# A change to a kernel

A Trainium2 kernel in raw Bass. Each change is traced through the code before it is run; then its result is given, and at the end why.

## The inputs

From the reference program:

~~~python
kernel_name = 'mk_dlrm_tower_d1_rec_r8_2fca9b'
~~~

The reference program's inputs, by name, type and shape:

~~~text
dense_ctx: float32 [512, 16]
ids: int32 [512, 32]
tbl_0: float32 [12500, 256]
tbl_1: float32 [1000, 256]
tbl_2: float32 [1000, 256]
tbl_3: float32 [1250, 256]
tbl_4: float32 [12500, 256]
tbl_5: float32 [12500, 256]
tbl_6: float32 [12500, 256]
tbl_7: float32 [1000, 256]
tbl_8: float32 [12500, 256]
tbl_9: float32 [1000, 256]
tbl_10: float32 [1250, 256]
tbl_11: float32 [1250, 256]
tbl_12: float32 [1000, 256]
tbl_13: float32 [1250, 256]
tbl_14: float32 [1000, 256]
tbl_15: float32 [1000, 256]
tbl_16: float32 [12500, 256]
tbl_17: float32 [1250, 256]
tbl_18: float32 [12500, 256]
tbl_19: float32 [1250, 256]
tbl_20: float32 [12500, 256]
tbl_21: float32 [1250, 256]
tbl_22: float32 [1250, 256]
tbl_23: float32 [1000, 256]
tbl_24: float32 [1000, 256]
tbl_25: float32 [1250, 256]
tbl_26: float32 [1250, 256]
tbl_27: float32 [1250, 256]
tbl_28: float32 [1250, 256]
tbl_29: float32 [1250, 256]
tbl_30: float32 [1000, 256]
tbl_31: float32 [1000, 256]
W_top1: float32 [512, 512]
b_top1: float32 [512]
W_top2: float32 [512, 256]
b_top2: float32 [256]
W_top3: float32 [256, 1]
~~~

## The kernel

This version passes the check below. Parts that the changes do not touch are left out, as marked.

~~~python
from contextlib import ExitStack
import concourse.bass as bass
from concourse import mybir
F32 = mybir.dt.float32
I32 = mybir.dt.int32
U8 = mybir.dt.uint8
ALU = mybir.AluOpType
ACT = mybir.ActivationFunctionType
P = 128
FIELDS = 32
QUADS = P // FIELDS
BATCH = 512
DIM = 256
CHUNKS = DIM // P
GROUPS = BATCH // QUADS
SLOTS = FIELDS // QUADS
H1 = 512
H2 = 256
N1 = H1 // P
N2 = H2 // P
DENSE = 16
ROW_BYTES = DIM * 4
BLOCK = 128
BLOCKS = BATCH // BLOCK
BLOCK_GROUPS = BLOCK // QUADS
HOTS = (0, 4, 4, 2)
HOT = max(HOTS)
HOT_CHUNKS = 8
HOT_BATCH = BATCH - BLOCK
UNIT = tuple((l, b) for b in range(BLOCKS - 1) for l in range(HOT - HOTS[b + 1], HOT))
UNITS = len(UNIT)
UNIT_STEPS = HOT_CHUNKS * CHUNKS
MASKS = 3
COLD = tuple(FIELDS - hot for hot in HOTS)
OWN = tuple(QUADS * cold for cold in COLD)
BLOCK_FETCHES = tuple(BLOCK_GROUPS - hot for hot in HOTS)
FIRST_FETCH = tuple(sum(BLOCK_FETCHES[:b]) for b in range(BLOCKS))
FETCHES = sum(BLOCK_FETCHES)
PAIRS = FETCHES // 2
RING = 10
PARTS = tuple((BLOCK_GROUPS * b + first, BLOCK_GROUPS * b + end) for b in range(BLOCKS)
              for first, end in (((0, 16), (16, 32)) if b < BLOCKS - 2 else
                                 ((0, 16), (16, 24), (24, 32)) if b < BLOCKS - 1 else
                                 ((0, 8), (8, 16), (16, 24), (24, 32))))
SET = 32
SETS = BLOCK // SET
FIRST_SET = len(PARTS) - SETS
HALF = FIELDS // 2
FOURS = HALF // QUADS
PACKED = FOURS + 1
ALONE = ((3, 15, 0), (2, 11, 60))
MOVED = ((1, 7, 20, 0), (0, 3, 24, 1))
DENSE_ALONE = 104
MOVES = len(ALONE) + len(MOVED)
SINGLE = (43, 83, 109)
SP_ROWS = 320
ACT_ROWS = P * len(SINGLE) - SP_ROWS
ACT_ROW_PAIRS = range(10, 42)
LOAD = 32
GATHERED = tuple(n for n in range(FETCHES) if n not in SINGLE)
FIRST_IDLE_PASSES = (26, 36)
WIDE = H2 // QUADS
TAIL = H2 + WIDE
SETS_AT = {52: ("h1", 0), 53: ("turn", 0), 54: ("h2", 0), 55: ("h1", 1), 56: ("turn", 1), 57: ("h2", 1)}
def block_of(fetch):
    return max(b for b in range(BLOCKS) if fetch >= FIRST_FETCH[b])
def group_of(fetch):
    b = block_of(fetch)
    return BLOCK_GROUPS * b + fetch - FIRST_FETCH[b]
def groups_by(pair):
    fetch = 2 * pair + 2
    return group_of(fetch) if fetch < FETCHES else GROUPS
def last_pair(b):
    return (FIRST_FETCH[b] + BLOCK_FETCHES[b]) // 2 - 1
def dots_by_pair():
    at = {}
    for part, (_, end) in enumerate(PARTS[:-1]):
        ready = next(pair for pair in range(PAIRS) if groups_by(pair) >= end)
        if part >= FIRST_SET:
            first, pieces = ready + 1, ((0, 4), (4, 8))
        elif end == BLOCK_GROUPS * (BLOCKS - 1):
            first, pieces = ready + 2, ((0, 8),)
        elif end == BLOCK_GROUPS * (BLOCKS - 1) - 8:
            first, pieces = ready + 2, ((0, 4), (4, 8))
        else:
            first, pieces = ready + 2, ((0, 2), (2, 4), (4, 6), (6, 8))
        for i, piece in enumerate(pieces):
            at.setdefault(first + i, []).append((part, piece))
    return at
DOTS_AT = dots_by_pair()
MOVE_AT = {**{20 + n: ((0, n),) for n in range(MOVES)}, **{34 + n: ((1, n),) for n in range(MOVES)},
           45: ((2, 0), (2, 1)), 46: ((2, 2), (2, 3))}
def mlp_stages():
    at = {}
    for n in range(2 * N1):
        at.setdefault(26 + n, []).append(("h1", 0, n // 2, n % 2, 2))
    for m in range(N2):
        at.setdefault(35 + m, []).append(("h2", 0, m))
    at.setdefault(38, []).append(("y", 0))
    for n in range(N1):
        at.setdefault(40 + n, []).append(("h1", 1, n // 2, n % 2, 2))
    for m in range(2, N1):
        at.setdefault(42 + m, []).append(("h1", 1, m, 0, 1))
    for m in range(N2):
        at.setdefault(47, []).append(("h2", 1, m))
    at.setdefault(48, []).append(("y", 1))
    for m in range(N1):
        at.setdefault(48 + m, []).append(("h1", 2, m, 0, 1))
    for m in range(N2):
        at.setdefault(53, []).append(("h2", 2, m))
    at.setdefault(54, []).append(("y", 2))
    return at
MLP_AT = mlp_stages()
def lookups_by_pair():
    at = {}
    pair = 1
    for unit in range(UNITS):
        first = 0
        for steps in (5, 5, 6) if unit in (0, 1, 2, 7) else (3, 3, 3, 3, 4) if unit > 7 else (4, 4, 4, 4):
            at[pair] = (unit, first, first + steps)
            first += steps
            pair += 1
    return at
LOOKUP_AT = lookups_by_pair()
UNIT_END = {unit: pair for pair, (unit, _, end) in LOOKUP_AT.items() if end == UNIT_STEPS}
FIRST_USE = {l: min(n for n, (table, _) in enumerate(UNIT) if table == l) for l, _ in UNIT}
UNIT_START = {unit: pair for pair, (unit, first, _) in LOOKUP_AT.items() if first == 0}
TAIL_AT = 17
LOAD_AT = {TAIL_AT: ("tail",), 1: ("table", 1, 0), 2: ("table", 1, 1), 4: ("table", 2, 0), 5: ("table", 2, 1), 6: ("ids", 1),
           7: ("table", 3, 0), 8: ("table", 3, 1), 9: ("ids", 2),
           **{10 + n: ("w1_packed", n) for n in range(PACKED)}, 16: ("w2",),
           **{24 + n: ("w1", n) for n in range(SLOTS)}}
def tower_kernel(nc, ids, single_ids, hot_ids, hot_tables, tables, dense, w1, w1_packed, w2, vectors, tail, y):
    with ExitStack() as ctx:
        def sb(name, shape, dt=F32):
            return ctx.enter_context(nc.sbuf_tensor(name, shape, dt))
        def psum(name, shape):
            return ctx.enter_context(nc.psum_tensor(name, shape, F32))
        def sem(name):
            return ctx.enter_context(nc.semaphore(name))
        ids_sb = sb("ids_sb", [P, 2, FETCHES], I32)
        idx = sb("idx", [P, FETCHES], I32)
        ident = sb("ident", [P, P])
        rows = sb("rows", [P, RING, DIM])
        single_sb = sb("single_sb", [1, 2, SP_ROWS + ACT_ROWS], I32)
        row_at = sb("row_at", [1, SP_ROWS + ACT_ROWS], I32)
        single_rows = sb("single_rows", [P, len(SINGLE), DIM])
        hot_ids_sb = sb("hot_ids_sb", [P, BLOCKS - 1, HOT, BLOCK], I32)
        hot_number_i = sb("hot_number_i", [P, HOT_CHUNKS], I32)
        hot_number = sb("hot_number", [P, HOT_CHUNKS])
        hot_sb = sb("hot_sb", [P, HOT, HOT_CHUNKS, DIM])
        mask = sb("mask", [P, MASKS, HOT_CHUNKS, BLOCK])
        hot_xt = sb("hot_xt", [P, CHUNKS, HOT_BATCH, HOT])
        xt = sb("xt", [P, 2, CHUNKS, 2, QUADS, FIELDS])
        last_xt = sb("last_xt", [P, BLOCKS - 1, CHUNKS, HOT, QUADS, FIELDS])
        z = sb("z", [P, SLOTS, BATCH])
        z_alone = sb("z_alone", [P, BATCH - BLOCK])
        w1_sb = sb("w1_sb", [P, SLOTS, H1])
        w1_packed_sb = sb("w1_packed_sb", [P, PACKED, H1])
        w2_sb = sb("w2_sb", [P, N1, H2])
        vec_sb = sb("vec_sb", [P, N1 + 2 * N2])
        h1 = sb("h1", [P, N1, BLOCK])
        tail_sb = sb("tail_sb", [P, TAIL])
        set_sums = sb("set_sums", [P, SETS, P])
# ... lines 165 to 168 left out
        adder = sb("adder", [P, SET])
        h2 = sb("h2", [P, N2, BLOCK])
        y_row = sb("y_row", [1, BATCH])
        single_u8 = single_rows[:].bitcast(U8)
        tables_u8 = tables.rearrange("r d -> (r d)").bitcast(U8)
        b1 = vec_sb[:, 0:N1]
        b2 = vec_sb[:, N1:N1 + N2]
        w3 = vec_sb[:, N1 + N2:N1 + 2 * N2]
        b2_row = tail_sb[:, 0:H2]
        w3_wide = tail_sb[:, H2:TAIL]
        xt_ps = psum("xt_ps", [P, 2, CHUNKS, 2, P])
        gram_ps = psum("gram_ps", [P, 3, 16, FIELDS])
        hot_ps = psum("hot_ps", [P, 4, BLOCK])
        act_ps = psum("act_ps", [P, 4, BLOCK])
        dve_ps = psum("dve_ps", [P, 4, BLOCK])
        h1_ps = [act_ps[:, 0, :], dve_ps[:, 0, :], act_ps[:, 1, :], dve_ps[:, 1, :]]
        h2_ps = [act_ps[:, 2, :], dve_ps[:, 2, :]]
        y_ps = dve_ps[0:1, 3, :]
        last_ps = [xt_ps[:, PAIRS % 2, 0, 0, :], hot_ps[:, 0, :]]
        last_shared_ps = [xt_ps[:, PAIRS % 2, 0:1, 0:1, OWN[-1]:P], hot_ps[:, 0:1, OWN[-1]:P].unsqueeze(1)]
        last_banks = [gram_ps[:, n].rearrange("p a b -> p (a b)")[:, 0:P]
                      for n in ((len(PARTS) - 2) % 3, (len(PARTS) - 3) % 3)]
        set_sum_ps = [hot_ps[:, 2, :]] * (SETS - 1) + [last_banks[0]]
        set_turned_ps = [hot_ps[:, 3, :]] * (SETS - 1) + [last_banks[1]]
        set_h2_ps = [act_ps[:, 3, 0:WIDE]] * (SETS - 1) + [dve_ps[:, 0, 0:WIDE]]
        set_y_ps = [xt_ps[0:1, n // (SETS - 1), 0, 0, SET * n:SET * (n + 1)] for n in range(SETS)]
        ids_loaded = sem("ids_loaded")
        single_loaded = sem("single_loaded")
        hot_ids_loaded = [sem(f"hot_ids_loaded_{n}") for n in range(BLOCKS - 1)]
        hot_loaded = [[sem(f"hot_loaded_{l}_{n}") for n in range(2)] for l in range(HOT)]
        dense_loaded = sem("dense_loaded")
        w1_loaded = sem("w1_loaded")
        w1_packed_loaded = sem("w1_packed_loaded")
        z_zeroed = sem("z_zeroed")
        dense_alone_loaded = sem("dense_alone_loaded")
        moved = [sem(f"moved_{b}") for b in range(BLOCKS - 1)]
        w2_loaded = sem("w2_loaded")
        vec_loaded = sem("vec_loaded")
# ... lines 207 to 216 left out
        rows_landed = [sem(f"rows_landed_{n}") for n in range(RING)]
        single_landed = [sem(f"single_landed_{n}") for n in range(len(SINGLE))]
        transposed = sem("transposed")
        xt_ready = sem("xt_ready")
        xt_last_dve = sem("xt_last_dve")
        xt_last_act = sem("xt_last_act")
        hot_placed = sem("hot_placed")
        hot_placed_last = sem("hot_placed_last")
# ... lines 225 to 247 left out
        z_by_quad = z[:].rearrange("p s (g q) -> p q g s", q=QUADS)
        def copy_dots(copy, quads, part, piece):
            first, end = PARTS[part]
            for q, jq in [(q, jq) for q in quads for jq in range(QUADS)][piece[0]:piece[1]]:
                if first < BLOCK_GROUPS * (BLOCKS - 1):
                    last = copy(
                        z_by_quad[FIELDS * jq:FIELDS * (jq + 1), q, first:end, :].rearrange(
                            "p g (h s) -> p g h s", s=FOURS),
                        gram_ps[FIELDS * q:FIELDS * (q + 1), part % 3, 0:end - first, :].rearrange(
                            "p g (h j s) -> p j g h s", j=QUADS, s=FOURS)[:, jq])
                    continue
                lo = 1 if jq == 0 else 0
                last = copy(
                    z_by_quad[FIELDS * jq:FIELDS * (jq + 1), q, first:end, lo:SLOTS],
                    gram_ps[FIELDS * q:FIELDS * (q + 1), part % 3, 0:end - first, SLOTS * jq + lo:SLOTS * (jq + 1)])
            return last
        def copy_own(copy, pair, places):
            bank = pair % 2
            if block_of(2 * pair) == 0:
                return copy(xt[:, bank, :, places].rearrange("p k l q f -> p (k l q f)"),
                            xt_ps[:, bank, :, places].rearrange("p k l r -> p (k l r)"))
            b = block_of(2 * pair)
            return copy(xt[:, bank, :, places].rearrange("p k l q f -> p (k l) q f")[:, :, :, 0:COLD[b]],
                        xt_ps[:, bank, :, places, 0:OWN[b]].rearrange("p k l (q f) -> p (k l) q f", q=QUADS))
        def copy_shared(copy, fetch, ps, chunks, count):
            b = block_of(fetch)
            field = fetch - FIRST_FETCH[b]
            to = last_xt[:, b - 1, chunks, 0:HOTS[b]].rearrange("p k g q f -> p k (g q) f")
            return copy(to[:, :, :, field:field + count].rearrange("p k s f -> p k f s"), ps)
        def place_hot(copy, pair):
            s = QUADS * group_of(2 * pair) - BLOCK
            b = block_of(2 * pair)
            return copy(xt[:, pair % 2].rearrange("p k l q f -> p k (l q) f")[:, :, :, COLD[b]:FIELDS],
                        hot_xt[:, :, s:s + 2 * QUADS, HOT - HOTS[b]:HOT])
        def place_hot_last(copy, b):
            s = BLOCK * b - QUADS * HOTS[b]
            return copy(last_xt[:, b - 1, :, 0:HOTS[b]].rearrange("p k g q f -> p k (g q) f")[:, :, :, COLD[b]:FIELDS],
                        hot_xt[:, :, s:s + QUADS * HOTS[b], HOT - HOTS[b]:HOT])
        def fetch_rows(engine, kind, lo, hi):
            _, starts = nc.values_load_multi_w_load_instructions(
                row_at[:, lo:hi], engines=[kind], min_val=0, max_val=(tables.shape[0] - 1) * ROW_BYTES,
                skip_runtime_bounds_check_because="each DMA checks its own address against the table's end")
            for n, start in enumerate(starts):
                at, p = divmod(lo + n, P)
                yield engine.dma_start(single_u8[p:p + 1, at, :], tables_u8[bass.ds(start, ROW_BYTES)]
                                       ).then_inc(single_landed[at], 16)
        block = ctx.enter_context(nc.Block())
        @block.sync
        def _(sp):
            sp.dma_start(ids_sb[:], ids).then_inc(ids_loaded, 16)
            sp.dma_start(single_sb[:], single_ids).then_inc(single_loaded, 16)
            sp.wait_ge(row_at_ready, 1)
            for lo in range(0, SP_ROWS, LOAD):
                for _ in fetch_rows(sp, mybir.EngineType.SP, lo, min(lo + LOAD, SP_ROWS)):
                    pass
            sp.wait_ge(y_copied, BLOCKS + 1)
            sp.dma_start(y.rearrange("b o -> o b"), y_row[:]).then_inc(y_stored, 16)
            sp.wait_ge(y_stored, 16)
        @block.gpsimd
        def _(pool):
            nc.gpsimd.iota(hot_number_i[:], pattern=[[1, HOT_CHUNKS]], base=0,
                           channel_multiplier=HOT_CHUNKS).then_inc(numbered, 1)
            nc.gpsimd.memset(ident[:], 0.0).then_inc(ident_zeroed, 1)
            pool.wait_ge(ident_zeroed, 1)
            nc.gpsimd.affine_select(out=ident[:], in_=ident[:], compare_op=ALU.not_equal, fill=1.0,
                                    base=0, pattern=[[-1, P]], channel_multiplier=1).then_inc(ident_ready, 1)
            pool.wait_ge(idx_ready, 1)
            for n, fetch in enumerate(GATHERED):
                if n == RING:
                    pool.wait_ge(idx_ready, 2)
                if n >= RING:
                    pool.wait_ge(transposed, GATHERED[n - RING] + 1)
                pool.indirect_dma_start(rows[:, n % RING, :], None, tables,
                                        bass.IndirectOffsetOnAxis(idx[:, fetch:fetch + 1], 0)
                                        ).then_inc(rows_landed[n % RING], 16)
        @block.tensor
        def _(pe):
            def fetched(fetch):
                if fetch in SINGLE:
                    n = SINGLE.index(fetch)
                    pe.wait_ge(single_landed[n], 16 * P)
                    return single_rows[:, n, :]
                n = GATHERED.index(fetch)
                pe.wait_ge(rows_landed[n % RING], 16 * (n // RING + 1))
                return rows[:, n % RING, :]
            def transpose_fetch(fetch):
                x = fetched(fetch)
                for k in range(CHUNKS):
                    last = nc.tensor.transpose(xt_ps[:, fetch // 2 % 2, k, fetch % 2, :], x[:, P * k:P * (k + 1)],
                                               ident[:])
                last.then_inc(transposed, 1)
            def gram_group(g, group_xt):
                part = max(n for n in range(len(PARTS)) if g >= PARTS[n][0])
                at = g - PARTS[part][0]
                if at == 0 and part >= 3:
                    pe.wait_ge(z_dve, part - 2)
                    pe.wait_ge(z_act, part - 2)
                for k in range(CHUNKS):
                    for q in range(QUADS):
                        x = group_xt[:, k, q, :]
                        last = nc.tensor.matmul(gram_ps[FIELDS * q:FIELDS * (q + 1), part % 3, at, :],
                                                x, x, start=(k == 0), stop=(k == CHUNKS - 1))
                last.then_inc(gram_done, 1)
            def gram_fetch(fetch):
                gram_group(group_of(fetch), xt[:, fetch // 2 % 2, :, fetch % 2])
            def gram_last(b):
                pe.wait_ge(hot_placed_last, b)
                for n in range(HOTS[b]):
                    gram_group(BLOCK_GROUPS * (b + 1) - HOTS[b] + n, last_xt[:, b - 1, :, n])
            def wait_placed(pair):
                if block_of(2 * pair) > 0:
                    pe.wait_ge(hot_placed, pair - last_pair(0))
            def gram_pair(pair):
                pe.wait_ge(xt_ready, pair + 1)
                wait_placed(pair)
                for place in range(2):
                    gram_fetch(2 * pair + place)
                b = block_of(2 * pair)
                if b and pair == last_pair(b):
                    gram_last(b)
            def look_up(unit, first, end):
                l, b = UNIT[unit]
                for step in range(first, end):
                    k, c = divmod(step, HOT_CHUNKS)
                    if step == 0:
                        pe.wait_ge(mask_ready, unit + 1)
                        if unit:
                            pe.wait_ge(hot_copied, unit)
                    if unit == FIRST_USE[l] and k == 0 and c % (HOT_CHUNKS // 2) == 0:
                        pe.wait_ge(hot_loaded[l][2 * c // HOT_CHUNKS], 16)
                    last = nc.tensor.matmul(hot_ps[:, k, :], hot_sb[:, l, c, P * k:P * (k + 1)],
                                            mask[:, unit % MASKS, c, :],
                                            start=(c == 0), stop=(c == HOT_CHUNKS - 1))
                if end == UNIT_STEPS:
                    last.then_inc(looked_up, 1)
            def idle(passes):
                for _ in range(passes):
                    nc.tensor.transpose(hot_ps[:, 0, :], ident[:], ident[:])
            def h1_part(b, m, n, count):
                if n == 0:
                    if m == 0 and b:
                        pe.wait_ge(h2_act, b)
                    elif m == 1 and b:
                        pe.wait_ge(y_copied, b)
                    elif m >= 2:
                        pe.wait_ge(h1_dve if m % 2 else h1_act, 2 * b + 1)
                if n == 0 and m == 0:
                    parts = sum(end <= BLOCK_GROUPS * (b + 1) for _, end in PARTS)
                    pe.wait_ge(z_dve, parts)
                    pe.wait_ge(z_act, parts)
                    if b == 0:
                        pe.wait_ge(dense_alone_loaded, 16)
                        pe.wait_ge(w1_packed_loaded, 16 * PACKED)
                    pe.wait_ge(moved[b], 16 * MOVES)
                middle = PACKED - PACKED // count
                for s in range(middle * n, PACKED if n == count - 1 else middle):
# ... lines 404 to 409 left out
            def set_h1_sums(n):
                if n == 0:
                    pe.wait_ge(dense_loaded, 16)
                    pe.wait_ge(w1_loaded, 16 * SLOTS)
                    pe.wait_ge(hot_copied, UNITS)
                elif n < SETS - 1:
                    pe.wait_ge(set_h1_act, n)
                pe.wait_ge(z_dve, FIRST_SET + n + 1)
                pe.wait_ge(z_act, FIRST_SET + n + 1)
                first = BLOCK * (BLOCKS - 1) + SET * n
                for s in range(SLOTS):
                    for m in range(N1):
                        last = nc.tensor.matmul(set_sum_ps[n][SET * m:SET * (m + 1), :], z[:, s, first:first + SET],
                                                w1_sb[:, s, P * m:P * (m + 1)],
                                                start=(s == 0), stop=(s == SLOTS - 1))
                last.then_inc(set_summed, 1)
            def set_turn(n):
                if n == SETS - 1:
                    pe.wait_ge(last_copied_dve, 1)
                else:
                    pe.wait_ge(set_copied, n + 1)
                nc.tensor.transpose(set_turned_ps[n], set_sums[:, n, :], ident[:]).then_inc(set_turned, 1)
            def set_h2(n):
                if n == 0:
                    pe.wait_ge(tail_loaded, 16)
                    pe.wait_ge(adder_ready, 1)
                    pe.wait_ge(h2_act, BLOCKS - 1)
                elif n == SETS - 1:
                    pe.wait_ge(y_copied, BLOCKS - 1)
                else:
                    pe.wait_ge(set_parts_dve, n)
# ... lines 441 to 453 left out
            def set_y(n):
                pe.wait_ge(set_parts_dve, n + 1)
                nc.tensor.matmul(set_y_ps[n], set_parts[:, n:n + 1], adder[:]).then_inc(set_y_done, 1)
            def set_at(pair):
                if pair in SETS_AT:
                    kind, n = SETS_AT[pair]
                    if kind == "h1":
                        set_h1_sums(n)
                    elif kind == "turn":
                        set_turn(n)
                    else:
                        set_h2(n)
            def h2_part(b, m):
                if b == 0:
                    pe.wait_ge(w2_loaded, 16)
                pe.wait_ge(h1_act, 2 * b + 2)
                for k in (0, 2, 1, 3):
                    if m == 0 and k % 2:
                        pe.wait_ge(h1_dve, 2 * b + k // 2 + 1)
                    last = nc.tensor.matmul(h2_ps[m], w2_sb[:, k, P * m:P * (m + 1)],
                                            h1[:, k, :], start=(k == 0), stop=(k == N1 - 1))
                last.then_inc(h2_done, 1)
            def y_all(b):
                if b == 0:
                    pe.wait_ge(vec_loaded, 16)
                pe.wait_ge(h2_dve, b + 1)
                for m in reversed(range(N2)):
                    if m == 0:
                        pe.wait_ge(h2_act, b + 1)
                    last = nc.tensor.matmul(y_ps, w3[:, m:m + 1], h2[:, m, :],
                                            start=(m == N2 - 1), stop=(m == 0))
                last.then_inc(y_done, 1)
            def mlp_at(pair):
                for kind, *what in MLP_AT.get(pair, ()):
                    if kind == "h1":
                        h1_part(*what)
                    elif kind == "h2":
                        h2_part(*what)
                    else:
                        y_all(*what)
            pe.wait_ge(ident_ready, 1)
            idle(FIRST_IDLE_PASSES[0])
            for place in range(2):
                transpose_fetch(place)
            idle(FIRST_IDLE_PASSES[1])
            for pair in range(1, PAIRS - 1):
                for place in range(2):
                    transpose_fetch(2 * pair + place)
# ... lines 502 to 505 left out
                set_at(pair)
            gram_pair(PAIRS - 2)
            transpose_fetch(FETCHES - 2)
            x = fetched(FETCHES - 1)
            pe.wait_ge(set_h1_act, 2)
            for k in range(CHUNKS):
                last = nc.tensor.transpose(last_ps[k], x[:, P * k:P * (k + 1)], ident[:])
            last.then_inc(transposed, 1)
            pe.wait_ge(xt_ready, PAIRS)
            wait_placed(PAIRS - 1)
            gram_fetch(FETCHES - 2)
            pe.wait_ge(xt_last_dve, 1)
            pe.wait_ge(xt_last_act, 1)
            gram_fetch(FETCHES - 1)
            gram_last(BLOCKS - 1)
            set_h1_sums(SETS - 2)
            set_h1_sums(SETS - 1)
            set_turn(SETS - 2)
            set_turn(SETS - 1)
            set_y(0)
            set_y(1)
            set_h2(SETS - 2)
            set_h2(SETS - 1)
            set_y(SETS - 2)
            set_y(SETS - 1)
        def last_own(copy, k):
            return copy(xt[:, (PAIRS - 1) % 2, k, 1, :, 0:COLD[-1]],
                        last_ps[k][:, 0:OWN[-1]].rearrange("p (q f) -> p q f", q=QUADS))
        def last_shared(copy, k):
            return copy_shared(copy, FETCHES - 1, last_shared_ps[k], slice(k, k + 1), 1)
        @block.vector
        def _(dve):
            dve.wait_ge(ids_loaded, 16)
            for lo, hi in ((0, RING + 1), (RING + 1, FETCHES)):
                nc.vector.tensor_tensor(idx[:, lo:hi], ids_sb[:, 0, lo:hi], ids_sb[:, 1, lo:hi],
                                        ALU.add).then_inc(idx_ready, 1)
            dve.wait_ge(single_loaded, 16)
            nc.vector.tensor_tensor(row_at[:], single_sb[:, 0, :], single_sb[:, 1, :],
                                    ALU.add).then_inc(row_summed, 1)
            dve.wait_ge(row_summed, 1)
            nc.vector.tensor_scalar(row_at[:], row_at[:], ROW_BYTES, None, ALU.mult).then_inc(row_at_ready, 1)
            nc.vector.memset(z_alone[:], 0.0).then_inc(z_zeroed, 1)
            nc.vector.memset(z[0:FIELDS, 0, BATCH - BLOCK:BATCH], 1.0).then_inc(z_zeroed, 1)
            dve.wait_ge(numbered, 1)
            nc.vector.tensor_copy(hot_number[:], hot_number_i[:]).then_inc(number_ready, 1)
            def make_mask(unit):
                l, b = UNIT[unit]
                if unit == 0:
                    dve.wait_ge(number_ready, 1)
                if unit == 0 or b != UNIT[unit - 1][1]:
                    dve.wait_ge(hot_ids_loaded[b], 16)
                if unit >= MASKS:
                    dve.wait_ge(looked_up, unit - MASKS + 1)
                for c in range(HOT_CHUNKS):
                    last = nc.vector.tensor_scalar(mask[:, unit % MASKS, c, :],
                                                   hot_ids_sb[:, b, l, :],
                                                   hot_number[:, c:c + 1], None, ALU.is_equal)
                last.then_inc(mask_ready, 1)
            def copy_pair(pair):
                dve.wait_ge(transposed, 2 * pair + 2)
                if block_of(2 * pair):
                    copy_shared(nc.vector.tensor_copy, 2 * pair, xt_ps[:, pair % 2, :, :, OWN[block_of(2 * pair)]:P],
                                slice(0, CHUNKS), 2)
                copy_own(nc.vector.tensor_copy, pair, slice(0, 2)).then_inc(xt_ready, 1)
            def dots(part, piece):
                dve.wait_ge(gram_done, PARTS[part][1])
                last = copy_dots(nc.vector.tensor_copy, (0, 1), part, piece)
                if piece[1] == 8:
                    last.then_inc(z_dve, 1)
            def h1_relu(b, m):
                dve.wait_ge(h1_done, N1 * b + m + 1)
                nc.vector.tensor_scalar(h1[:, m, :], h1_ps[m], b1[:, m:m + 1], 0.0,
                                        ALU.add, ALU.max).then_inc(h1_dve, 1)
            def h2_relu(b):
                dve.wait_ge(h2_done, N2 * b + 2)
                nc.vector.tensor_scalar(h2[:, 1, :], h2_ps[1], b2[:, 1:2], 0.0,
                                        ALU.add, ALU.max).then_inc(h2_dve, 1)
            def y_copy(b):
                dve.wait_ge(y_done, b + 1)
                nc.vector.tensor_copy(y_row[:, BLOCK * b:BLOCK * (b + 1)], y_ps).then_inc(y_copied, 1)
            def set_sum_terms(n):
                if n == 0:
                    dve.wait_ge(tail_loaded, 16)
                dve.wait_ge(set_h2_done, n + 1)
                nc.vector.scalar_tensor_tensor(set_terms[:, n, :], set_h2_ps[n], 0.0, w3_wide, ALU.max, ALU.mult,
                                               accum_out=set_parts[:, n:n + 1]).then_inc(set_parts_dve, 1)
            def mlp_behind(pair):
                if SETS_AT.get(pair - 1, ("", 0))[0] == "h2":
                    set_sum_terms(SETS_AT[pair - 1][1])
                for kind, b, *what in MLP_AT.get(pair - 1, ()):
                    if kind == "h1" and what[0] % 2 and what[1] == what[2] - 1:
                        h1_relu(b, what[0])
                    elif kind == "h2" and what[0] == 1:
                        h2_relu(b)
                    elif kind == "y":
                        y_copy(b)
            for pair in range(PAIRS - 1):
                if pair == 2:
                    dve.wait_ge(vec_loaded, 16)
                mlp_behind(pair)
                copy_pair(pair)
                if pair == 0:
                    make_mask(0)
                    make_mask(1)
                for unit in range(2, UNITS):
                    if pair == UNIT_START[unit] - 2:
                        make_mask(unit)
                for part, piece in DOTS_AT.get(pair, ()):
                    dots(part, piece)
                if pair == UNIT_END[UNITS - 1]:
                    dve.wait_ge(ident_ready, 1)
                    for q in range(QUADS):
                        here = slice(SET * q, SET * (q + 1))
                        nc.vector.tensor_copy(adder[here, :], ident[here, here])
                    nc.vector.tensor_copy(first_row[:], ident[:, 0:1].to_broadcast([P, SET])
                                          ).then_inc(adder_ready, 1)
            part = len(PARTS) - 1
            dve.wait_ge(transposed, FETCHES - 1)
            copy_shared(nc.vector.tensor_copy, FETCHES - 2, xt_ps[:, (PAIRS - 1) % 2, :, 0:1, OWN[-1]:P],
                        slice(0, CHUNKS), 1)
            copy_own(nc.vector.tensor_copy, PAIRS - 1, slice(0, 1)).then_inc(xt_ready, 1)
            dve.wait_ge(transposed, FETCHES)
            last_own(nc.vector.tensor_copy, 0)
            last_shared(nc.vector.tensor_copy, 0).then_inc(xt_last_dve, 1)
            dots(part, (0, 8))
            set_sum_terms(1)
            n = SETS - 1
            dve.wait_ge(set_summed, SETS)
            nc.vector.tensor_copy(set_sums[:, n, :], set_sum_ps[n]).then_inc(last_copied_dve, 1)
            dve.wait_ge(set_turned, SETS)
            nc.vector.tensor_scalar(set_h1[:, n].rearrange("p m s -> p (m s)"), set_turned_ps[n], 0.0, None,
                                    ALU.max).then_inc(last_h1_dve, 1)
            set_sum_terms(SETS - 2)
            set_sum_terms(SETS - 1)
            first = BLOCK * (BLOCKS - 1)
            for half, (lo, hi) in enumerate(((0, SETS - 1), (SETS - 1, SETS))):
                dve.wait_ge(set_y_done, hi)
                nc.vector.tensor_copy(y_row[:, first + SET * lo:first + SET * hi],
                                      xt_ps[0:1, half, 0, 0, SET * lo:SET * hi]).then_inc(y_copied, 1)
        @block.scalar
        def _(act):
            hot_by_row = hot_tables.rearrange("l (p c) d -> l p c d", c=HOT_CHUNKS)
            def load_table(l, n):
                half = slice(n * HOT_CHUNKS // 2, (n + 1) * HOT_CHUNKS // 2)
                act.dma_start(hot_sb[:, l, half, :], hot_by_row[l, :, half, :]).then_inc(hot_loaded[l][n], 16)
            def load_ids(b):
                act.dma_start(hot_ids_sb[:, b].rearrange("p l n -> p (l n)"),
                              hot_ids[b:b + 1, :].to_broadcast([P, HOT * BLOCK])
                              ).then_inc(hot_ids_loaded[b], 16)
# ... lines 655 to 679 left out
            def load_at(pair):
                if pair in LOAD_AT:
# ... lines 682 to 685 left out
                    elif kind == "ids":
                        load_ids(*what)
                    elif kind == "w1_packed":
                        act.dma_start(w1_packed_sb[:, what[0], :], w1_packed[:, what[0], :]
                                      ).then_inc(w1_packed_loaded, 16)
                    elif kind == "w1":
                        act.dma_start(w1_sb[:, what[0], :], w1[:, what[0], :]).then_inc(w1_loaded, 16)
                    elif kind == "tail":
                        act.dma_start(tail_sb[:], tail).then_inc(tail_loaded, 16)
                    else:
                        act.dma_start(w2_sb[:], w2.rearrange("(k p) n -> p k n", p=P)).then_inc(w2_loaded, 16)
            def all_rows():
                for lo in range(SP_ROWS, SP_ROWS + ACT_ROWS, LOAD):
                    yield from fetch_rows(act, mybir.EngineType.Activation, lo,
                                          min(lo + LOAD, SP_ROWS + ACT_ROWS))
            rows_left = all_rows()
            def some_rows(pair):
                if pair in ACT_ROW_PAIRS:
                    if pair == ACT_ROW_PAIRS[0]:
                        act.wait_ge(row_at_ready, 1)
                    for _ in range(ACT_ROWS // len(ACT_ROW_PAIRS)):
                        next(rows_left)
            def copy_looked_up(unit):
                l, b = UNIT[unit]
                act.wait_ge(looked_up, unit + 1)
                nc.scalar.copy(hot_xt[:, :, BLOCK * b:BLOCK * (b + 1), l], hot_ps[:, 0:CHUNKS, :]
                               ).then_inc(hot_copied, 1)
            def copy_set(n):
                act.wait_ge(set_summed, n + 1)
                nc.scalar.copy(set_sums[:, n, :], set_sum_ps[n]).then_inc(set_copied, 1)
            def set_relu(n):
                act.wait_ge(set_turned, n + 1)
                nc.scalar.activation(set_h1[:, n].rearrange("p m s -> p (m s)"), set_turned_ps[n],
                                     ACT.Relu).then_inc(set_h1_act, 1)
            def place(pair):
                if block_of(2 * pair):
                    act.wait_ge(hot_copied, sum(HOTS[:block_of(2 * pair) + 1]))
                    act.wait_ge(gram_done, groups_by(pair - 2))
                    place_hot(nc.scalar.copy, pair).then_inc(hot_placed, 1)
                    b = block_of(2 * pair)
                    if 2 * pair == FIRST_FETCH[b]:
                        place_hot_last(nc.scalar.copy, b).then_inc(hot_placed_last, 1)
            def dots(part, piece):
                act.wait_ge(gram_done, PARTS[part][1])
                last = copy_dots(nc.scalar.copy, (2, 3), part, piece)
                if piece[1] == 8:
                    last.then_inc(z_act, 1)
            def h1_relu(b, m, wait=True):
                if wait:
                    act.wait_ge(h1_done, N1 * b + m + 1)
                nc.scalar.activation(h1[:, m, :], h1_ps[m], ACT.Relu, bias=b1[:, m:m + 1]).then_inc(h1_act, 1)
            def h2_relu(b):
                act.wait_ge(h2_done, N2 * b + 1)
                nc.scalar.activation(h2[:, 0, :], h2_ps[0], ACT.Relu, bias=b2[:, 0:1]).then_inc(h2_act, 1)
            def mlp_behind(pair):
                for kind, b, *what in MLP_AT.get(pair - 1, ()):
                    if kind == "h1" and what[0] % 2 == 0 and what[1] == what[2] - 1:
                        h1_relu(b, what[0])
                    elif kind == "h2" and what[0] == 0:
                        h2_relu(b)
                if pair - 1 in SETS_AT:
                    kind, n = SETS_AT[pair - 1]
                    if kind == "h1":
                        copy_set(n)
                    elif kind == "turn":
                        set_relu(n)
            for pair in range(PAIRS - 1):
                mlp_behind(pair)
                for unit in range(UNITS):
                    if UNIT_END[unit] == pair - 1:
                        copy_looked_up(unit)
                place(pair + 1)
                if pair == 2:
                    act.wait_ge(vec_loaded, 16)
                for part, piece in DOTS_AT.get(pair, ()):
                    dots(part, piece)
                for b, n in MOVE_AT.get(pair, ()):
                    move_dots(b, n)
                load_at(pair)
                some_rows(pair)
            part = len(PARTS) - 1
            act.wait_ge(transposed, FETCHES)
            last_own(nc.scalar.copy, 1)
            last_shared(nc.scalar.copy, 1).then_inc(xt_last_act, 1)
            dots(part, (0, 8))
            copy_set(SETS - 2)
            set_relu(SETS - 2)
def interaction_weights(w_top1, b_top1, order):
    import numpy as np
    out = np.zeros((QUADS, FIELDS, SLOTS, w_top1.shape[1]), w_top1.dtype)
    number = np.zeros((FIELDS, FIELDS), np.int64)
    i, j = np.triu_indices(FIELDS, k=1)
    number[i, j] = number[j, i] = np.arange(len(i))
    out[j // SLOTS, i, j % SLOTS] = w_top1[number[order[i], order[j]]]
    out[0, :DENSE, 0] = w_top1[len(i):]
    out[0, DENSE, 0] = b_top1
    return out.reshape(P, SLOTS, -1)
def packed_weights(w_top1, order):
    import numpy as np
# ... lines 785 to 787 left out
    number[i, j] = number[j, i] = np.arange(len(i))
    alone = {quad: first for quad, _, first in ALONE}
    free = {quad: FIELDS * to + first for quad, _, first, to in MOVED}
    for a, b in zip(i, j):
        h, quad, s = b // HALF, b % HALF // FOURS, b % FOURS
        if h:
            at = (FIELDS * quad + a, s)
        elif quad in free:
            at = (free[quad] + a, s)
        else:
            at = (alone[quad] + FOURS * a + s, FOURS)
        out[at] = w_top1[number[order[a], order[b]]]
    out[DENSE_ALONE:DENSE_ALONE + DENSE, FOURS] = w_top1[len(i):]
    return out
def kernel(**inputs):
    import numpy as np
# ... lines 804 to 819 left out
    ids = np.stack([a["ids"][sample, field], starts[field]], axis=1)
# ... lines 821 to 837 left out
    tail = np.zeros((P, TAIL), a["b_top2"].dtype)
# ... lines 839 to 842 left out
    args = [nc.dram_tensor(name, x.shape, mybir.dt.from_np(x.dtype), kind="ExternalInput").ap()
            for name, x in arrays.items()]
    y = nc.dram_tensor("y", (BATCH, 1), F32, kind="ExternalOutput").ap()
# ... lines 846 to 849 left out
~~~

## The check

Each version is built for the chip and then run in the instruction-level simulator with its race detector on. The run must end, and the outputs must be finite and agree with the reference within bounds. A version can fail by a data race, a semaphore race, a deadlock, NaN or inf, wrong values, a read of memory that it has not written, or a refusal by the build. The simulator fills memory that was never written with NaN and refuses most reads of bytes that still belong to an earlier tile.

## Change 1, to the kernel above

~~~diff
--- before.py
+++ after.py
@@ -23,7 +23,7 @@
 BLOCK = 128
 BLOCKS = BATCH // BLOCK
 BLOCK_GROUPS = BLOCK // QUADS
-HOTS = (0, 4, 4, 2)
+HOTS = (0, 2, 2, 0)
 HOT = max(HOTS)
 HOT_CHUNKS = 8
 HOT_BATCH = BATCH - BLOCK
@@ -52,7 +52,7 @@
 MOVED = ((1, 7, 20, 0), (0, 3, 24, 1))
 DENSE_ALONE = 104
 MOVES = len(ALONE) + len(MOVED)
-SINGLE = (43, 83, 109)
+SINGLE = (43, 83, 111)
 SP_ROWS = 320
 ACT_ROWS = P * len(SINGLE) - SP_ROWS
 ACT_ROW_PAIRS = range(10, 42)
@@ -61,7 +61,9 @@
 FIRST_IDLE_PASSES = (26, 36)
 WIDE = H2 // QUADS
 TAIL = H2 + WIDE
-SETS_AT = {52: ("h1", 0), 53: ("turn", 0), 54: ("h2", 0), 55: ("h1", 1), 56: ("turn", 1), 57: ("h2", 1)}
+FIRST_PAIR = tuple(first // 2 for first in FIRST_FETCH)
+SETS_AT = {FIRST_PAIR[-1] + n: what for n, what in ((8, ("h1", 0)), (9, ("turn", 0)), (10, ("h2", 0)),
+                                                    (11, ("h1", 1)), (12, ("turn", 1)), (13, ("h2", 1)))}
 def block_of(fetch):
     return max(b for b in range(BLOCKS) if fetch >= FIRST_FETCH[b])
 def group_of(fetch):
@@ -72,6 +74,8 @@
     return group_of(fetch) if fetch < FETCHES else GROUPS
 def last_pair(b):
     return (FIRST_FETCH[b] + BLOCK_FETCHES[b]) // 2 - 1
+def placed_by(pair):
+    return sum(HOTS[block_of(2 * n)] > 0 for n in range(pair + 1))
 def dots_by_pair():
     at = {}
     for part, (_, end) in enumerate(PARTS[:-1]):
@@ -88,8 +92,9 @@
             at.setdefault(first + i, []).append((part, piece))
     return at
 DOTS_AT = dots_by_pair()
-MOVE_AT = {**{20 + n: ((0, n),) for n in range(MOVES)}, **{34 + n: ((1, n),) for n in range(MOVES)},
-           45: ((2, 0), (2, 1)), 46: ((2, 2), (2, 3))}
+MOVE_AT = {**{FIRST_PAIR[1] + 4 + n: ((0, n),) for n in range(MOVES)},
+           **{FIRST_PAIR[2] + 4 + n: ((1, n),) for n in range(MOVES)},
+           FIRST_PAIR[3] + 1: ((2, 0), (2, 1)), FIRST_PAIR[3] + 2: ((2, 2), (2, 3))}
 def mlp_stages():
     at = {}
     for n in range(2 * N1):
@@ -97,26 +102,24 @@
     for m in range(N2):
         at.setdefault(35 + m, []).append(("h2", 0, m))
     at.setdefault(38, []).append(("y", 0))
-    for n in range(N1):
-        at.setdefault(40 + n, []).append(("h1", 1, n // 2, n % 2, 2))
-    for m in range(2, N1):
-        at.setdefault(42 + m, []).append(("h1", 1, m, 0, 1))
+    for m in range(N1):
+        at.setdefault(FIRST_PAIR[2] + 9 + m, []).append(("h1", 1, m, 0, 1))
     for m in range(N2):
-        at.setdefault(47, []).append(("h2", 1, m))
-    at.setdefault(48, []).append(("y", 1))
+        at.setdefault(FIRST_PAIR[2] + 14, []).append(("h2", 1, m))
+    at.setdefault(FIRST_PAIR[2] + 15, []).append(("y", 1))
     for m in range(N1):
-        at.setdefault(48 + m, []).append(("h1", 2, m, 0, 1))
+        at.setdefault(FIRST_PAIR[3] + 4 + m, []).append(("h1", 2, m, 0, 1))
     for m in range(N2):
-        at.setdefault(53, []).append(("h2", 2, m))
-    at.setdefault(54, []).append(("y", 2))
+        at.setdefault(FIRST_PAIR[3] + 9, []).append(("h2", 2, m))
+    at.setdefault(FIRST_PAIR[3] + 10, []).append(("y", 2))
     return at
 MLP_AT = mlp_stages()
 def lookups_by_pair():
     at = {}
-    pair = 1
+    pair = 3
     for unit in range(UNITS):
         first = 0
-        for steps in (5, 5, 6) if unit in (0, 1, 2, 7) else (3, 3, 3, 3, 4) if unit > 7 else (4, 4, 4, 4):
+        for steps in (3, 3, 3, 3, 4):
             at[pair] = (unit, first, first + steps)
             first += steps
             pair += 1
@@ -126,8 +129,7 @@
 FIRST_USE = {l: min(n for n, (table, _) in enumerate(UNIT) if table == l) for l, _ in UNIT}
 UNIT_START = {unit: pair for pair, (unit, first, _) in LOOKUP_AT.items() if first == 0}
 TAIL_AT = 17
-LOAD_AT = {TAIL_AT: ("tail",), 1: ("table", 1, 0), 2: ("table", 1, 1), 4: ("table", 2, 0), 5: ("table", 2, 1), 6: ("ids", 1),
-           7: ("table", 3, 0), 8: ("table", 3, 1), 9: ("ids", 2),
+LOAD_AT = {TAIL_AT: ("tail",), 2: ("table", 1, 0), 3: ("table", 1, 1), 5: ("ids", 1),
            **{10 + n: ("w1_packed", n) for n in range(PACKED)}, 16: ("w2",),
            **{24 + n: ("w1", n) for n in range(SLOTS)}}
 def tower_kernel(nc, ids, single_ids, hot_ids, hot_tables, tables, dense, w1, w1_packed, w2, vectors, tail, y):
@@ -185,7 +187,6 @@
         h2_ps = [act_ps[:, 2, :], dve_ps[:, 2, :]]
         y_ps = dve_ps[0:1, 3, :]
         last_ps = [xt_ps[:, PAIRS % 2, 0, 0, :], hot_ps[:, 0, :]]
-        last_shared_ps = [xt_ps[:, PAIRS % 2, 0:1, 0:1, OWN[-1]:P], hot_ps[:, 0:1, OWN[-1]:P].unsqueeze(1)]
         last_banks = [gram_ps[:, n].rearrange("p a b -> p (a b)")[:, 0:P]
                       for n in ((len(PARTS) - 2) % 3, (len(PARTS) - 3) % 3)]
         set_sum_ps = [hot_ps[:, 2, :]] * (SETS - 1) + [last_banks[0]]
@@ -263,7 +264,7 @@
             return last
         def copy_own(copy, pair, places):
             bank = pair % 2
-            if block_of(2 * pair) == 0:
+            if not HOTS[block_of(2 * pair)]:
                 return copy(xt[:, bank, :, places].rearrange("p k l q f -> p (k l q f)"),
                             xt_ps[:, bank, :, places].rearrange("p k l r -> p (k l r)"))
             b = block_of(2 * pair)
@@ -351,19 +352,19 @@
             def gram_fetch(fetch):
                 gram_group(group_of(fetch), xt[:, fetch // 2 % 2, :, fetch % 2])
             def gram_last(b):
-                pe.wait_ge(hot_placed_last, b)
+                pe.wait_ge(hot_placed_last, sum(hot > 0 for hot in HOTS[:b + 1]))
                 for n in range(HOTS[b]):
                     gram_group(BLOCK_GROUPS * (b + 1) - HOTS[b] + n, last_xt[:, b - 1, :, n])
             def wait_placed(pair):
-                if block_of(2 * pair) > 0:
-                    pe.wait_ge(hot_placed, pair - last_pair(0))
+                if HOTS[block_of(2 * pair)]:
+                    pe.wait_ge(hot_placed, placed_by(pair))
             def gram_pair(pair):
                 pe.wait_ge(xt_ready, pair + 1)
                 wait_placed(pair)
                 for place in range(2):
                     gram_fetch(2 * pair + place)
                 b = block_of(2 * pair)
-                if b and pair == last_pair(b):
+                if HOTS[b] and pair == last_pair(b):
                     gram_last(b)
             def look_up(unit, first, end):
                 l, b = UNIT[unit]
@@ -517,7 +518,6 @@
             pe.wait_ge(xt_last_dve, 1)
             pe.wait_ge(xt_last_act, 1)
             gram_fetch(FETCHES - 1)
-            gram_last(BLOCKS - 1)
             set_h1_sums(SETS - 2)
             set_h1_sums(SETS - 1)
             set_turn(SETS - 2)
@@ -531,8 +531,6 @@
         def last_own(copy, k):
             return copy(xt[:, (PAIRS - 1) % 2, k, 1, :, 0:COLD[-1]],
                         last_ps[k][:, 0:OWN[-1]].rearrange("p (q f) -> p q f", q=QUADS))
-        def last_shared(copy, k):
-            return copy_shared(copy, FETCHES - 1, last_shared_ps[k], slice(k, k + 1), 1)
         @block.vector
         def _(dve):
             dve.wait_ge(ids_loaded, 16)
@@ -563,7 +561,7 @@
                 last.then_inc(mask_ready, 1)
             def copy_pair(pair):
                 dve.wait_ge(transposed, 2 * pair + 2)
-                if block_of(2 * pair):
+                if HOTS[block_of(2 * pair)]:
                     copy_shared(nc.vector.tensor_copy, 2 * pair, xt_ps[:, pair % 2, :, :, OWN[block_of(2 * pair)]:P],
                                 slice(0, CHUNKS), 2)
                 copy_own(nc.vector.tensor_copy, pair, slice(0, 2)).then_inc(xt_ready, 1)
@@ -621,12 +619,9 @@
                                           ).then_inc(adder_ready, 1)
             part = len(PARTS) - 1
             dve.wait_ge(transposed, FETCHES - 1)
-            copy_shared(nc.vector.tensor_copy, FETCHES - 2, xt_ps[:, (PAIRS - 1) % 2, :, 0:1, OWN[-1]:P],
-                        slice(0, CHUNKS), 1)
             copy_own(nc.vector.tensor_copy, PAIRS - 1, slice(0, 1)).then_inc(xt_ready, 1)
             dve.wait_ge(transposed, FETCHES)
-            last_own(nc.vector.tensor_copy, 0)
-            last_shared(nc.vector.tensor_copy, 0).then_inc(xt_last_dve, 1)
+            last_own(nc.vector.tensor_copy, 0).then_inc(xt_last_dve, 1)
             dots(part, (0, 8))
             set_sum_terms(1)
             n = SETS - 1
@@ -718,7 +713,7 @@
                 nc.scalar.activation(set_h1[:, n].rearrange("p m s -> p (m s)"), set_turned_ps[n],
                                      ACT.Relu).then_inc(set_h1_act, 1)
             def place(pair):
-                if block_of(2 * pair):
+                if HOTS[block_of(2 * pair)]:
                     act.wait_ge(hot_copied, sum(HOTS[:block_of(2 * pair) + 1]))
                     act.wait_ge(gram_done, groups_by(pair - 2))
                     place_hot(nc.scalar.copy, pair).then_inc(hot_placed, 1)
@@ -765,8 +760,7 @@
                 some_rows(pair)
             part = len(PARTS) - 1
             act.wait_ge(transposed, FETCHES)
-            last_own(nc.scalar.copy, 1)
-            last_shared(nc.scalar.copy, 1).then_inc(xt_last_act, 1)
+            last_own(nc.scalar.copy, 1).then_inc(xt_last_act, 1)
             dots(part, (0, 8))
             copy_set(SETS - 2)
             set_relu(SETS - 2)
~~~

### Trace

1. Hunks in order.
 - `HOTS` becomes (0, 2, 2, 0). It feeds `HOT`, `UNIT`, `COLD`, `OWN`, `FETCHES`, `PAIRS` and buffer shapes.
 - `SINGLE` has 111 for 109: `single_rows`, `GATHERED`.
 - `SETS_AT` is keyed from the new `FIRST_PAIR`; `placed_by` is new.
 - `MOVE_AT`, `mlp_stages`, `lookups_by_pair` and `LOAD_AT` get new pairs.
 - `last_shared_ps` and `last_shared` go, with the tail `copy_shared` and `gram_last(BLOCKS - 1)`.
 - `copy_own`, `copy_pair`, `place`, `wait_placed` and `gram_pair` now test `HOTS[...]`; `gram_last` counts hot blocks.
 - `last_own` now carries `xt_last_dve` and `xt_last_act`.

2. Constants. `COLD` = (32, 30, 30, 32), `OWN` = (128, 120, 120, 128), `BLOCK_FETCHES` = (32, 30, 30, 32), `FIRST_FETCH` = (0, 32, 62, 92). `FETCHES` = 124 and `PAIRS` = 62; formerly 118 and 59. `FIRST_PAIR` = (0, 16, 31, 46), and block 3 holds 16 pairs where it held 15. `UNIT` = (0,0), (1,0), (0,1), (1,1), so `UNITS` = 4. Hot buffers shrink, so space is no concern.

3. Lookups. The units occupy pairs 3-7, 8-12, 13-17 and 18-22. Is a mask overwritten early? Unit 3 is made at pair 16 behind `dve.wait_ge(looked_up, unit - MASKS + 1)`, that is 1, from unit 0 ending at pair 7. Table 1 is issued at pairs 2 and 3 and `look_up` waits on each half. Does `place(16)`, reached in ACT trip 15, find its values? It waits `hot_copied` >= 2, and unit 1 is copied in trip 13. `place(31)` in trip 30 needs 4, and unit 3 is copied in trip 23. No cycle here. The line at `UNIT_END[UNITS - 1]` puts the adder at DVE trip 22, well before its use.

4. Placement counts. Pairs 16..45 are hot: `placed_by(16)` = 1 and `placed_by(45)` = 30, and ACT increments once per hot pair. `gram_last(1)` waits `hot_placed_last` >= 1 and `gram_last(2)` waits 2; the two placements are at pairs 16 and 31. `groups_by(30)` is `group_of(62)` = 64, equal to 32 + 30 + 2 groups. For block 3 `wait_placed` does nothing, and `copy_own` fills all 32 fields from 128 columns, so no byte of `xt` is left to ACT. These counts agree.

5. MLP and moves. Part end 64 is ready at pair 30, its four pieces run at 32..35, and move (1, 0) comes at 35 after the dots of that trip. End 96 is ready at 45, copied at 47, and the moves are at 47 and 48. Block 1's h1 is at 40..43, h2 at 45, y at 46; block 2's are at 50..53, 55 and 56. With `count` 1, `middle` is 0 and `range(0, PACKED)` covers everything. The waits of `move_dots` are not printed, and the parts they need are copied no later than the trip of the move.

6. Tail PSUM. `PAIRS % 2` is now 0, so `last_ps[0]` lies in bank 0 of `xt_ps`, and the first fetch of the last pair, 61, in bank 1. Could the final transpose overwrite pair 60? `gram_pair(PAIRS - 2)` first waits `xt_ready` >= 61. `last_ps[1]` in `hot_ps` follows `pe.wait_ge(set_h1_act, 2)`. `set_y(0)` reuses bank 0 only after `xt_last_dve`, and bank 1 was released by `xt_ready` >= 62. Dropping the shared copies removes no wait, since both final semaphores are now on `last_own`.

7. `SINGLE`. Fetch 111 is in pair 55, inside block 3. `GATHERED` has 121 entries; slots and waits derive from it. `single_landed` stays per index.

8. `SETS_AT` becomes 54 h1 0, 55 turn 0, 56 h2 0, 57 h1 1, 58 turn 1, 59 h2 1. The PE loop is `range(1, PAIRS - 1)`, so 1..60 and all are issued. ACT handles pair 58 in trip 59, giving `set_relu(1)`. How does DVE handle pair 59? Its loop `for pair in range(PAIRS - 1)` runs 0..60, and `mlp_behind(60)` tests `SETS_AT.get(pair - 1, ("", 0))[0] == "h2"` with key 59. That is true, so `set_sum_terms(1)` runs in the loop.

 After the loop the unchanged line `set_sum_terms(1)` stands between `dots(part, (0, 8))` and `n = SETS - 1`. In the former version the loop ended at trip 57, which saw key 56, and h2 1 had key 57. There the explicit call was the only one. One extra pair in block 3 makes it the second.

9. Effect on `set_parts_dve`. Each call ends in `.then_inc(set_parts_dve, 1)`. DVE's sequence is now: terms 0 gives 1, terms 1 gives 2, terms 1 again gives 3, terms 2 gives 4, terms 3 gives 5. Does the repeat hang? Its `set_h2_done` >= 2 is already met, so it completes.

 The PE consumer is `pe.wait_ge(set_parts_dve, n + 1)` in `set_y`. `set_y(0)` needs 1 and `set_y(1)` needs 2, both true. `set_y(2)` needs 3, which the duplicate supplies; the write of `set_parts[:, 2:3]` brings 4. `set_y(3)` needs 4, supplied by terms 2; the write of `set_parts[:, 3:4]` brings 5.

10. Does something else order those reads? PE order is `set_h2(2)`, `set_h2(3)`, `set_y(2)`, `set_y(3)`. DVE performs terms 2 after `set_h2_done` >= 3 and terms 3 after `set_h2_done` >= 4. That orders DVE after PE's h2, not PE's later matmul after DVE. `set_h2(3)` waits `y_copied` >= 3, which the earlier blocks supply; part of its body is left out.

 For `set_y(3)` no hidden wait in `set_h2(3)` could help: terms 3 needs the result of `set_h2(3)`, `set_y(3)` follows on PE with threshold 4, and terms 2 meets it. The Trainium skill's overview states that engines run in parallel and synchronize only through semaphores, so nothing holds PE until terms 3 has written.

11. The duplicate's other accesses. It reads `act_ps[:, 3, 0:WIDE]`, which `set_h2(2)` rewrites behind `set_parts_dve` >= 2. PE first passes `set_turn(3)`, waiting on `last_copied_dve`, which DVE posts on a later instruction. The repeat's value equals the first. Less severe than step 10.

12. Symptom. `set_y(3)` is issued immediately behind the h2 matmuls, while DVE must still take the semaphore and run a fused multiply with accumulation. The column is probably unwritten then, so a read of memory that was not written is also plausible. The declaration of `set_parts` is presumably among the left-out lines; no printed line fills it beforehand. The unordered pair on `set_parts[:, 3:4]` exists on every schedule, and the detector compares exactly such accesses.

13. Weighing. The lookup, placement, MLP and PSUM changes are consistent. The fault is the repeated `set_sum_terms(1)`, which puts `set_parts_dve` one ahead. The forecast is a data race between DVE's write of `set_parts` and PE's `set_y` read, with a refused read of the unwritten column as the second possibility.

Verdict before the run: it fails with a data race (chance of passing: 4 in 100).

### Result

The version was refused by the build.

~~~text
ValueError: Grouped output dimensions ["k", "l", "q", "f"] are not adjacent in the input
  line 840, in kernel: tower_kernel(nc, *args, y)
  line 534, in tower_kernel: @block.vector
  line 622, in _: copy_own(nc.vector.tensor_copy, PAIRS - 1, slice(0, 1)).then_inc(xt_ready, 1)
  line 268, in copy_own: return copy(xt[:, bank, :, places].rearrange("p k l q f -> p (k l q f)"),
~~~

## Trying a fix

The message rejects grouping k, l, q and f. Change 1 gives block 3 no hot fields, so the new test `if not HOTS[block_of(2 * pair)]:` sends the tail's `copy_own(..., PAIRS - 1, slice(0, 1))` to the flat branch. One place has 128 elements per chunk, but chunks lie 256 apart, so they cannot merge into one dimension. The `xt_ps` view on the next line has the same slip. A repair must keep the chunk step; grouping `(k l)` apart from the columns does so for one or two places, as the hot branch already does. Steps 8 to 10 of the trace also hold: with 62 pairs, DVE trip 60 already runs `set_sum_terms(1)`, so the explicit call puts `set_parts_dve` one ahead. It is removed too.

~~~diff
--- before.py
+++ after.py
@@ -266,6 +266,6 @@
             bank = pair % 2
             if not HOTS[block_of(2 * pair)]:
-                return copy(xt[:, bank, :, places].rearrange("p k l q f -> p (k l q f)"),
-                            xt_ps[:, bank, :, places].rearrange("p k l r -> p (k l r)"))
+                return copy(xt[:, bank, :, places].rearrange("p k l q f -> p (k l) (q f)"),
+                            xt_ps[:, bank, :, places].rearrange("p k l r -> p (k l) r"))
             b = block_of(2 * pair)
             return copy(xt[:, bank, :, places].rearrange("p k l q f -> p (k l) q f")[:, :, :, 0:COLD[b]],
@@ -624,5 +624,4 @@
             last_own(nc.vector.tensor_copy, 0).then_inc(xt_last_dve, 1)
             dots(part, (0, 8))
-            set_sum_terms(1)
             n = SETS - 1
             dve.wait_ge(set_summed, SETS)
~~~

Both views become P by 2 by 128 in the tail and P by 4 by 128 elsewhere, with matching element order. The former version already grouped `(k l)` over one place, so the build should accept it. With the repeat gone, `set_parts_dve` reaches 3 and 4 exactly with sets 2 and 3, as `set_y` expects. The remaining risk is a wait or input in the left-out lines, such as those of `move_dots`, that is likely tied to the old pair numbers. Chance of passing: 86 in 100.

The patched version passed the check.

The pass confirms that both views now build in the tail and in full pairs, and that the program runs clean with one `set_sum_terms(1)`; it was not run on a chip. The patch cures the fault and gives up neither an overlap nor a part of the change. Removing the call was not tested alone, so the race it prevents rests on the count. The forecast's risk in the waits of `move_dots` was a guess at left-out lines.

## Why change 1 failed

A `rearrange` of a view may merge dimensions only where, dimensions of extent 1 aside, each outer step equals the inner step times the inner extent. The rule comes from the message and from the shape of `xt`: merging `k` with `l` and the columns needs both places in the slice.

Before the change the merging branch served block 0 only, always with `slice(0, 2)`. The old test was `block_of(2 * pair) == 0`, so block 3's tail call took the other branch, where `l` of extent 1 leaves `(k l)` legal.

For the second fault, a wait for at least a count orders a reader after the write it needs only if no earlier increment can make up that count. Before the change the explicit `set_sum_terms(1)` was the only call for that set, so each count stood for its own column of `set_parts`.

On a chip. The build refuses this version, so no program exists and nothing reaches a chip.

The trace in hindsight. Step 4 went wrong. It says that `copy_own` "fills all 32 fields from 128 columns", but never tried the branch with the other value of `places`. Its "no byte of `xt` is left to ACT" is also too wide: `last_own(nc.scalar.copy, 1)` still writes `xt` from ACT, under `xt_last_act`. Step 13 repeats the miss when it calls the placement changes consistent and names only the repeated `set_sum_terms(1)` as the fault. Step 6 looked at the tail's banks and semaphores and passed over the tail's call of `copy_own`, a line that the diff keeps as context. The declared shape of `xt` and that slice were enough to show the gap before a run.

The count in steps 8 and 9 stands. The race forecast from it was never run, because the build stopped first and the patched version removes the repeated call. That version keeps the new `SETS_AT` keys and leaves the call to DVE trip 60.

To carry over. When a changed condition sends a new caller into a branch that flattens a sliced view, recompute each merged dimension's step and extent for every slice that callers pass, here `slice(0, 1)` as well as `slice(0, 2)`.
